# A change to a kernel

A Trainium2 kernel in raw Bass. Each change is traced through the code before it is run; then its result is given, and at the end why.

## The inputs

The reference program's inputs, by name, type and shape:

~~~text
x: float32 [16, 128, 256]
ctx_1024: float32 [16, 128, 256]
L0_attn_rkv_w: float32 [1536, 256]
L0_attn_out_w: float32 [256, 512]
L0_attn_time_decay: float32 [256]
L0_attn_time_first: float32 [256]
L0_attn_time_decay_rev: float32 [256]
L0_attn_time_first_rev: float32 [256]
L0_xattn_Wq: float32 [256, 256]
L0_xattn_bq: float32 [256]
L0_xattn_Wk: float32 [256, 256]
L0_xattn_bk: float32 [256]
L0_xattn_Wv: float32 [256, 256]
L0_xattn_bv: float32 [256]
L0_xattn_Wo: float32 [256, 256]
L0_xattn_bo: float32 [256]
L0_ffn_w_q: float32 [1024, 256]
L0_ffn_w_k: float32 [256, 256]
L0_ffn_w_v: float32 [256, 256]
L0_ffn_w_o: float32 [256, 1024]
L0_ffn_g1: float32 [256]
L0_ffn_g2: float32 [256]
L0_ffn_w_gate: float32 [8, 256]
L0_ffn_w1: float32 [8, 896, 256]
L0_ffn_w3: float32 [8, 896, 256]
L0_ffn_w2: float32 [8, 256, 896]
~~~

## The kernel

This version passes the check below. Parts that the changes do not touch are left out, as marked.

~~~python
from contextlib import ExitStack
import numpy as np
import concourse.bass as bass
from concourse import mybir
F32 = mybir.dt.float32
I32 = mybir.dt.int32
BF16 = mybir.dt.bfloat16
ALU = mybir.AluOpType
ACT = mybir.ActivationFunctionType
AX = mybir.AxisListType
P = 128
B, S, D = 16, 128, 256
TOK = B * S
DC = D // P
GROUPS, GB = 4, 4
# ... lines 16 to 22 left out
E, FFN = 8, 896
FC = FFN // P
LEVELS = 15.0
TILES = 14
NUMBERS = 3 + E
WHOLES = 2 * E
ROWS = P
BLOCKS = (2 * TOK + E * (ROWS - 1)) // ROWS
# ... lines 31 to 35 left out
EPS = 1e-5
C_ID, C_COS, C_SIN, C_MASK, C_BEFORE, C_ONES, C_HEAD = 0, 128, 256, 384, 512, 640, 768
C_IOTA, C_TOKEN, C_LANE = 776, 784, 800
C_PLACE, C_SPARE = 928, 960
C_END = 999
class Steps:
    def __init__(self, eng, sem):
        self.eng, self.sem, self.start, self.base, self.at = eng, sem, 0, 0, 0
    def did(self, ins):
        ins.then_inc(self.sem, 1)
        self.at += 1
    def wait(self):
        self.eng.wait_ge(self.sem, self.base + self.at)
    def turn(self, i, per):
        self.base, self.at = self.start + i * per, 0
    def done(self, turns, per):
        assert self.at == per, f"{self.at} steps a turn, not {per}"
        self.start += turns * per
        self.base, self.at = self.start, 0
# ... lines 55 to 60 left out
class Shared:
    def __init__(self, nc, t, out, top):
        self.nc, self.t, self.out, self.top = nc, t, out, top
        self.steps = {}
        def dram(name, shape, dt=F32):
            return nc.dram_tensor(name, shape, dt, kind="Internal").ap()
        self.numbers_d = dram("numbers_d", (NUMBERS, P, JOB))
        self.levels_d = dram("levels_d", (WHOLES, P, JOB), BF16)
# ... lines 69 to 75 stand in the diff
        self.ident = self.consts[:, C_ID:C_ID + P]
        self.magic = self.buffer(top, "magic", [1])
        self.minus_magic = self.buffer(top, "minus_magic", [1])
        self.minus_half = self.buffer(top, "minus_half", [4])
        self.logits = self.buffer(top, "logits", [B, E])
        self.ident16 = self.buffer(top, "ident16", [P], BF16)
        self.shares = self.buffer(top, "shares", [2, B])
        self.token_of = self.buffer(top, "token_of", [BLOCKS], I32)
# ... lines 84 to 90 left out
        self.row_res = [self.buffer(top, f"row_res{j}", [D]) for j in range(2)]
# ... lines 92 to 104 left out
        self.rows_in = [self.semaphore(f"rows_in{j}") for j in range(2)]
# ... lines 106 to 116 left out
        self.s_consts = self.semaphore("s_consts")
        self.s_fill = self.semaphore("s_fill")
        self.s_held = self.semaphore("s_held")
    def semaphore(self, name):
        return self.top.enter_context(self.nc.semaphore(name))
    def buffer(self, stack, name, shape, dt=F32):
        return stack.enter_context(self.nc.sbuf_tensor(name, [P] + shape, dt))
    def begin(self, sp, stage):
        sp.sem_inc(self.begun, 1)
# ... lines 126 to 136 left out
    def load_cross_weights(self, sp):
# ... lines 138 to 141 left out
        for m in range(2):
            sp.dma_start(self.bias_rows[:, m, :], t["rows"][m:m + 1, :].to_broadcast([P, D])).then_inc(self.cross_loads, 16)
    def load_cross_rows(self, sp, j, n):
        sp.dma_start(self.x_in[j][:, :], self.mixed_d[bass.ds(n * S, S), :]).then_inc(self.rows_in[j], 16)
        sp.dma_start(self.ctx_t[j][:, :, :], self.t["ctx_t"].rearrange("(c p) n -> p c n", p=P)[
            :, :, bass.ds(n * S, S)]).then_inc(self.rows_in[j], 16)
# ... lines 148 to 150 left out
    def load_attend_rows(self, sp, dst, sem, n):
        sp.dma_start(dst[:, :], self.crossed_d[bass.ds(n * S, S), :]).then_inc(sem, 16)
    def load_attend_weights(self, sp):
# ... lines 154 to 158 left out
        for m in range(2):
            sp.dma_start(self.gains[:, m, :], t["rows"][2 + m:3 + m, :].to_broadcast([P, D])).then_inc(self.attend_loads, 16)
MAX, MIN, SCALE, INV, BASE, LOW, HIGH, TMP = range(8)
# ... lines 162 to 167 left out
def group_bias(dve, st, a, spaced):
    def step(ins):
        st.did(ins)
        st.wait()
# ... lines 172 to 174 left out
    st.wait()
# ... lines 176 to 181 left out
def group_steps(dve, st, a, groups):
    def step(ins):
        st.did(ins)
        st.wait()
# ... lines 186 to 190 left out
    step(dve.scalar_tensor_tensor(out=a[:, TMP, :], in0=a[:, MIN, :], scalar=-1.0, in1=a[:, INV, :],
                                  op0=ALU.mult, op1=ALU.mult))
# ... lines 193 to 196 left out
def prep_stage(k):
# ... lines 198 to 212 left out
    TURNS = NUMBERS // 3 - 1
    DVE_TILES = 10
    def in_pipeline(emit, eng, st=None, per=None):
# ... lines 216 to 224 left out
    def sync(sp):
# ... lines 226 to 232 left out
        def element(j, n, more=True, begin=False):
# ... lines 234 to 238 left out
        for j in range(3):
            load(j, j)
            sp.sem_inc(stored[j], 16)
# ... lines 242 to 255 left out
        st = k.steps["dve"]
# ... lines 257 to 273 left out
    def scalar(act):
        def round_levels(j, n):
            act.wait_ge(scale_ready, n + 1)
            for a in range(TILES):
                last = act.activation(level[j][:, a, :], raw[j][:, a, :], ACT.Identity, bias=k.magic[:, :],
                                      scale=stat[j][:, INV, a:a + 1])
            last.then_inc(rounded, 1)
        def take_tiles(j, n, i):
            act.wait_ge(stored[j], 16 * i + 16)
            for b in range(BANKS_JOB):
                tiles = min(4, TILES - 4 * b)
                act.wait_ge(tiles_turned, n * BANKS_JOB + b + 1)
                act.copy(turned[j][:, 4 * b:4 * b + tiles, :],
                         banks[:, 4 * (j % 2) + b, 0:tiles * P].rearrange("p (a b) -> p a b", a=tiles)).then_inc(bank_read, 1)
        def element(j, n, i, more):
            if more > 1:
                round_levels((j + 2) % 3, n + 2)
            take_tiles(j, n, i)
        round_levels(0, 0)
        round_levels(1, 1)
        in_pipeline(element, act)
    def gpsimd(pool):
        def element(j, n, i, more):
            pool.wait_ge(rounded, n + 1)
            pool.sem_inc(k.s_held, 1)
            for a in range(DVE_TILES, TILES):
                last = pool.tensor_scalar(level[j][:, a, :], level[j][:, a, :], stat[j][:, LOW, a:a + 1],
                                          stat[j][:, HIGH, a:a + 1], ALU.max, ALU.min)
            last.then_inc(pool_clipped, 1)
            pool.wait_ge(clipped, n + 1)
            pool.wait_ge(pool_clipped, n + 1)
            pool.sem_inc(k.s_held, 1)
            for a in range(TILES):
                last = pool.tensor_scalar(level[j][:, a, :], level[j][:, a, :], -MAGIC,
                                          stat[j][:, SCALE, a:a + 1], ALU.add, ALU.mult)
            last.then_inc(dequantised, 1)
        pool.sem_inc(dequantised, 3)
        in_pipeline(element, pool)
# ... lines 312 to 325 left out
def mix_stage(k):
# ... lines 327 to 329 left out
    LOADS = 6
    with ExitStack() as own:
        step_decay = k.buffer(own, "step_decay", [UNITS])
        top = [k.buffer(own, f"top{p}", [GB, S + 1]) for p in range(2)]
# ... lines 334 to 363 left out
    def in_groups(emit, eng, st=None, per=None):
# ... lines 365 to 400 left out
        def project(g, u, n, wait=True):
# ... lines 402 to 423 left out
        def step(u, n, g, is_first, is_last):
            if u < 2 or not is_last:
                project(g + (u + 2) // UNITS, (u + 2) % UNITS, n + 2)
            if u == 1 and not is_first:
                copy_rows(g - 1)
                for out in (0, 1):
                    project_out(out, n - 5 + out)
            if u == 2 and not is_first:
                for out in (2, 3):
                    project_out(out, n - 6 + out)
# ... lines 434 to 440 left out
        st = k.steps["act"]
# ... lines 442 to 455 left out
        def step(u, n, g, is_first, is_last):
            if u < 2 or not is_last:
                begin((u + 2) % UNITS, n + 2)
# ... lines 459 to 466 left out
    def gpsimd(pool):
        st = k.steps["pool"]
# ... lines 469 to 487 left out
        def scale(g):
            pool.wait_ge(mix_var, g + 2)
            pool.tensor_tensor(ln_scale[:, :], ln_eps[:, :], k.minus_half[:, 0:GB], ALU.pow).then_inc(mix_scale, 1)
        def step(u, n, g, is_first, is_last):
            if u < 3 or not is_last:
                new_parts((u + 1) % UNITS, n + 1)
            add_old(u, n)
            if u == 2 and not is_first:
                scale(g - 1)
# ... lines 497 to 504 left out
    def vector(dve):
        st = k.steps["dve"]
# ... lines 507 to 555 left out
        def norm_rows(g):
            dve.wait_ge(mix_scale, g + 1)
            dve.wait_ge(mix_stored, 16 * g + 16)
            for b in range(GB):
                last = dve.tensor_scalar(k.mixed[:, b, :], rows_out[:, b, :], ln_mean[:, b, 0:1], ln_scale[:, b:b + 1],
                                         ALU.subtract, ALU.mult)
            last.then_inc(mix_normed, 1)
        def step(u, n, g, is_first, is_last):
            scans(u, n)
            if u < 2 or not is_last:
                gaps((u + 2) % UNITS, n + 2)
            if u == 3 and not is_first:
                norm_rows(g - 1)
            if u and not is_first:
                dve.wait_ge(unit_joined, n - UNITS)
            if u or not is_first:
                finish((u - 1) % UNITS, n - 1)
            if u == 2 and not is_first:
                norm(g - 1)
# ... lines 575 to 601 left out
def cross_stage(k):
# ... lines 603 to 661 left out
    LOADS = 7
    TURNS = B // 2
    TURN, QK, V, SCORES, PROBS_T, HEADS = 0, 1, 2, 3, 5, 7
    joined_read = k.semaphore("joined_read")
    def in_steps(emit, eng, st=None, per=None):
# ... lines 667 to 676 left out
        for j, n, more in ((1, B - 3, 2), (0, B - 2, 1), (1, B - 1, 0)):
# ... lines 678 to 690 left out
        def step(j, n, i, prev, more):
            if more == 2:
                sp.wait_ge(rounded, n + 1)
                k.load_whole(sp, j, n + 2)
                sp.wait_ge(v_ready, n + 1)
                sp.wait_ge(bias_added, n + 1)
                k.load_cross_rows(sp, j, n + 2)
            if more:
                store_steps(1 - j, n + 1)
            if prev:
                store(1 - j, n - 1)
            store_whole(j, n)
# ... lines 703 to 717 left out
    def tensor(pe):
# ... lines 719 to 800 left out
        def step(j, n, i, prev, more):
            def tiles(r):
                turn_whole(j, n, r, min(more, 1))
            scores(j, 1, n)
            if prev:
                turn_heads(1 - j, n - 1, 1)
            turn_probs(0, n)
            if prev:
                join(1 - j, n - 1, 1)
            if more:
                front(1 - j, n + 1, i + 1)
            tiles(0)
            sums(j, 0, n)
            tiles(1)
            turn_probs(1, n)
            if more:
                scores(1 - j, 0, n + 1)
            tiles(2)
            sums(j, 1, n)
            tiles(3)
# ... lines 821 to 825 left out
    def scalar(act):
# ... lines 827 to 833 left out
        def take_qk(j, n):
            act.wait_ge(qk_ready, n + 1)
            for c in range(DC):
                act.activation(k_t[j][:, c, :], banks[:, QK, (DC + c) * P:(DC + c + 1) * P], ACT.Identity,
                               bias=bqk[:, DC + c:DC + c + 1])
            for c in range(DC):
                last = act.activation(q_t[j][:, c, :], banks[:, QK, c * P:(c + 1) * P], ACT.Identity,
                                      bias=bqk[:, c:c + 1])
            last.then_inc(qk_read, 1)
        def soften(h, n):
            act.wait_ge(scores_read, 2 * n + h + 1)
            act.activation(probs[h][:, :, :], probs[h][:, :, :], ACT.Exp, scale=float(XK) ** -0.5).then_inc(exp_ready, 1)
# ... lines 846 to 854 left out
        def round_part(j, n, part):
# ... lines 856 to 859 left out
            for a in ROUND_PARTS[part]:
                last = act.activation(level[j][:, a, :], raw[j][:, a, :], ACT.Identity, bias=stat[j][:, BIAS, a:a + 1],
                                      scale=stat[j][:, INV, a:a + 1])
            if part == 2:
                last.then_inc(rounded, 1)
        def take_whole(j, n, r, i):
# ... lines 866 to 868 left out
            tiles = range(4 * r, min(4 * r + 4, TILES))
            act.copy(whole_t[j][:, tiles.start:tiles.stop, :], banks[:, TURN, 0:len(tiles) * P].rearrange(
                "p (a b) -> p a b", a=len(tiles))).then_inc(whole_read, 1)
        def step(j, n, i, prev, more):
            def tiles(r):
                take_whole(j, n, r, i + 1 - j if prev else 0)
            if prev:
                back(1 - j, n - 1)
            collect(0, n)
            soften(1, n)
            if more:
                take_x(1 - j, n + 1)
            if more:
                round_part(1 - j, n + 1, 0)
                take_qk(1 - j, n + 1)
            tiles(0)
            if more:
                round_part(1 - j, n + 1, 1)
            tiles(1)
            collect(1, n)
            tiles(2)
            if more:
                round_part(1 - j, n + 1, 2)
            tiles(3)
            if more:
                soften(0, n + 1)
# ... lines 895 to 901 left out
    def gpsimd(pool):
        pool.wait_ge(k.begun, k.begins["cross"])
        pool.wait_ge(k.cross_loads, 16 * LOADS)
# ... lines 905 to 915 left out
        def scale(j, n):
            pool.wait_ge(cross_var, n + 1)
            pool.tensor_tensor(ln[j][:, 9:10], ln[j][:, 8:9], k.minus_half[:, 0:1], ALU.pow).then_inc(cross_scale, 1)
        def make_whole(j, n):
            pool.wait_ge(clipped, n + 1)
            pool.sem_inc(k.s_held, 1)
# ... lines 922 to 925 left out
        def step(j, n, i, prev, more):
            make_whole(j, n)
            if prev:
                scale(1 - j, n - 1)
            if more:
                add_bias(1 - j, n + 1, i + 1, not prev)
                spread_keys(1 - j, 0, n + 1)
                spread_keys(1 - j, 1, n + 1)
# ... lines 934 to 938 left out
    def vector(dve):
        st = k.steps["dve"]
# ... lines 941 to 944 left out
        def peaks(h, n):
# ... lines 946 to 948 left out
            st.wait()
            dve.wait_ge(probs_turned, 4 * n + 2 * h + 2)
            dve.tensor_tensor(probs[h][:, :, :], chunk, wide(peak[h][:, :], S), ALU.subtract).then_inc(scores_read, 1)
        def normalise(j, n):
# ... lines 953 to 955 left out
            st.wait()
# ... lines 957 to 964 left out
        def join_norm(j, n, i):
            dve.wait_ge(cross_scale, n + 1)
            dve.wait_ge(k.cross_stored[j], 16 * i + 16)
            dve.tensor_scalar(crossed[j][:, :], joined[j][:, :], ln[j][:, 6:7], ln[j][:, 9:10],
                              ALU.subtract, ALU.mult).then_inc(cross_normed, 1)
# ... lines 970 to 981 left out
        def step(j, n, i, prev, more):
            clip(j, n)
            peaks(1, n)
            if more:
                steps_of(1 - j, n + 1, i + 1 if prev else 0)
            if prev:
                join_stats(1 - j, n - 1)
            if more:
                take_values(1 - j, n + 1)
            if more == 2:
                range_of(j, n + 2, i + 2 - j)
            if more:
                peaks(0, n + 1)
            normalise(j, n)
            if prev:
                join_norm(1 - j, n - 1, i)
        dve.wait_ge(k.begun, k.begins["cross"])
        dve.wait_ge(k.cross_loads, 16 * LOADS)
        dve.sem_inc(joined_read, 1)
        dve.sem_inc(heads_ready, 1)
# ... lines 1002 to 1012 left out
        join_norm(1, B - 1, TURNS - 1)
        st.done(1, st.at)
    return sync, tensor, vector, scalar, gpsimd
def attend_stage(k):
    nc, t, banks = k.nc, k.t, k.banks
    weights, gate_w, gains = k.attend_w, k.gate_w, k.gains
    QKV = (QH + 2 * KVH) * HD
# ... lines 1020 to 1026 stand in the diff
    with ExitStack() as own:
        squares = [k.buffer(own, f"squares{a}", [D]) for a in range(2)]
        rms = [k.buffer(own, f"rms{a}", [3]) for a in range(2)]
        xn = k.buffer(own, "xn", [D])
        xn_t = k.buffer(own, "xn_t", [DC, S])
# ... lines 1032 to 1037 left out
        q_turn = k.buffer(own, "q_turn", [QH, S])
        k_turn = k.buffer(own, "k_turn", [KVH, S])
        probs = k.buffer(own, "att_probs", [QH, S])
        low_peak = k.buffer(own, "low_peak", [QH])
        total = k.buffer(own, "att_total", [QH])
        share = k.buffer(own, "att_share", [QH])
        probs_turn = k.buffer(own, "probs_turn", [QH, S])
        o_turn = k.buffer(own, "o_turn", [QH, S])
        hidden = [k.buffer(own, f"hidden{j}", [D]) for j in range(2)]
        normed = [k.buffer(own, f"normed{j}", [D]) for j in range(2)]
        hn_turn = k.buffer(own, "hn_turn", [DC, S])
        parts = [k.buffer(own, f"normed_parts{j}", [3, D], BF16) for j in range(2)]
        rest = k.buffer(own, "normed_rest", [D])
    names = ("xn_var xn_scale xn_ready xn_turned xn_t_ready kv_ready q_ready roped_q q_rot_ready kv_scaled "
             "kv_rounded k_rot_ready q_turned q_t_ready k_turned k_t_ready scores2 masked peaked exped share_ready probs_ready probs_turned2 "
             "probs_t2 o_summed o_t_ready hidden_ready hn_var hn_scale hn_ready residual_ready hn_turned hn_t_ready logits_ready parts_ready").split()
    s = {n: k.semaphore(n) for n in names}
# ... lines 1055 to 1060 stand in the diff
    HALF_HD = HD // 2
    def in_steps(emit, eng, st=None, per=None):
        for n in range(3):
            emit(n % 2, n, (n - 1) // 2, n, 3)
        if st:
            st.done(1, st.at)
        with eng.Fori(0, TURNS - 3) as i:
# ... lines 1068 to 1073 left out
        for j, n, more in ((1, B - 3, 2), (0, B - 2, 1), (1, B - 1, 0)):
            emit(j, n, (n - 1) // 2, 2, more)
    def sync(sp):
# ... lines 1077 to 1080 left out
        def load_expert(j, n, i):
            sp.dma_start(k.levels[:, bass.ds(n, 1), :].rearrange("p o a -> p (o a)"),
                         k.levels_d[bass.ds(n, 1)].rearrange("o p a -> (o p) a")).then_inc(k.expert_loads, 16)
            sp.dma_start(k.down[:, bass.ds(n, 1), :].rearrange("p o a -> p (o a)"),
                         k.numbers_d[bass.ds(i + 3, 1), :, j * (JOB // 2):(j + 1) * (JOB // 2)].rearrange("o p a -> (o p) a")).then_inc(k.expert_loads, 16)
        def element(j, n, i, rows=True, res=True):
            load_expert(j, n, i)
            sp.wait_ge(s["parts_ready"], n + 3)
# ... lines 1089 to 1094 stand in the diff
                load_row(1 - j, n + 5)
        sp.dma_start(k.level_steps[:, :, :, :].rearrange("p m f c -> p m (f c)"),
# ... lines 1097 to 1102 stand in the diff
            for j in range(2):
                element(j, 2 * i + j, i)
        for n in range(B - 6, B):
            element(n % 2, n, n // 2, n + 5 < B, n + 2 < B)
        for j in range(2):
            sp.wait_ge(attend_stored[j], 16 * TURNS + 16)
    def tensor(pe):
        pe.wait_ge(k.begun, k.begins["attend"])
        pe.wait_ge(k.attend_loads, 16 * LOADS)
# ... lines 1112 to 1179 left out
        def step(j, n, i, prev, more):
            scores(n)
            if prev == 2:
                turn_hn(j, n - 2)
            if more:
                project_kv(n + 1)
            if prev == 2:
                route(n - 2)
            if more:
                project_q(n + 1)
            if more >= 2:
                turn_x(n + 2)
            if prev:
                join(n - 1)
            turn_probs(n)
            if more:
                for m in range(2):
                    turn_q(n + 1, m, more >= 2)
            for m in range(KVH):
                sums(j, n, m)
                if more and m == 0:
                    turn_k(n + 1)
# ... lines 1202 to 1214 left out
    def scalar(act):
        act.wait_ge(k.begun, k.begins["attend"])
        act.wait_ge(k.attend_loads, 16 * LOADS)
# ... lines 1218 to 1220 left out
        def round_kv(n):
            act.wait_ge(s["kv_scaled"], n + 1)
            for a in range(2 * KVH):
                part = banks[:, KV, a * HD:(a + 1) * HD]
                last = act.activation(part, part, ACT.Identity,
                                      bias=kv_stat[:, LOW, a:a + 1], scale=kv_stat[:, INV, a:a + 1])
# ... lines 1227 to 1231 left out
        def take_k(n):
            act.wait_ge(s["k_turned"], n + 1)
            act.copy(k_turn[:, :, :], banks[:, KV, 0:KVH * S].rearrange("p (a s) -> p a s", a=KVH)).then_inc(
# ... lines 1235 to 1253 left out
        def take_logits(n):
            act.wait_ge(s["logits_ready"], n + 1)
            act.copy(k.logits[:, bass.ds(n, 1), :], banks[:, TURN:TURN + 1, D:D + E]).then_inc(k.logits_read, 1)
        def step(j, n, i, prev, more):
            if prev == 2:
                take_hn(n - 2)
                take_logits(n - 2)
            soften(n)
            if more:
                round_kv(n + 1)
            if more >= 2:
                take_x(n + 2)
            take_probs(n)
            if more:
                for m in range(2):
                    take_q(n + 1, m)
            for m in range(KVH):
                take_outputs(n, m)
                if more and m == 0:
                    take_k(n + 1)
        act.sem_inc(k.logits_read, 1)
# ... lines 1275 to 1285 left out
    def gpsimd(pool):
        st = k.steps["pool"]
        pool.wait_ge(k.begun, k.begins["attend"])
        pool.wait_ge(k.attend_loads, 16 * LOADS)
        def rotate(n, m):
            heads = slice(4 * m, 4 * m + 4)
            pool.wait_ge(s["roped_q"], 2 * n + m + 1)
            pool.tensor_tensor(q_rot[:, heads, :], q_rot[:, heads, :], q_sin[:, heads, :],
                               ALU.add).then_inc(s["q_rot_ready"], 1)
# ... lines 1295 to 1304 stand in the diff
            st.did(pool.tensor_copy(parts[j][:, 0, :], normed[j][:, :]))
            st.wait()
            st.did(pool.tensor_tensor(rest[:, :], normed[j][:, :], parts[j][:, 0, :], ALU.subtract))
            st.wait()
            pool.sem_inc(k.s_held, 1)
            st.did(pool.tensor_copy(parts[j][:, 1, :], rest[:, :]))
            st.wait()
            pool.tensor_tensor(parts[j][:, 2, :], rest[:, :], parts[j][:, 1, :], ALU.subtract).then_inc(s["parts_ready"], 1)
        def step(j, n, i, prev, more):
            pool.wait_ge(s["share_ready"], n + 1)
            pool.tensor_tensor(probs[:, :, :], probs[:, :, :], wide(share[:, :], S), ALU.mult).then_inc(s["probs_ready"], 1)
            if more:
                for m in range(2):
                    rotate(n + 1, m)
            if prev:
                scale(1, "hn", n - 1)
# ... lines 1321 to 1327 stand in the diff
        scale(0, "xn", 1)
        for m in range(2):
            rotate(0, m)
# ... lines 1331 to 1337 stand in the diff
        st = k.steps["dve"]
        dve.wait_ge(k.begun, k.begins["attend"])
        dve.wait_ge(k.attend_loads, 16 * LOADS)
        cos, sin = k.consts[:, C_COS:C_COS + HD], k.consts[:, C_SIN:C_SIN + HD]
        mask = k.consts[:, C_MASK:C_MASK + S]
        def mean_square(a, rows, name):
            st.did(dve.tensor_tensor_reduce(squares[a][:, :], rows, rows, 1.0, 0.0, ALU.mult, ALU.add, rms[a][:, 0:1]))
            st.wait()
            dve.tensor_scalar(rms[a][:, 1:2], rms[a][:, 0:1], 1.0 / D, EPS, ALU.mult, ALU.add).then_inc(s[name + "_var"], 1)
# ... lines 1347 to 1367 left out
        def kv_stats(n):
# ... lines 1369 to 1373 left out
            st.wait()
            st.did(dve.tensor_tensor(a[:, TMP, :], a[:, MAX, :], a[:, MIN, :], ALU.subtract))
            st.wait()
            st.did(dve.tensor_scalar(a[:, SCALE, :], a[:, TMP, :], 1e-5, 1.0 / LEVELS, ALU.max, ALU.mult))
            st.wait()
            st.did(dve.reciprocal(a[:, INV, :], a[:, SCALE, :]))
            st.wait()
            st.did(dve.scalar_tensor_tensor(out=a[:, TMP, :], in0=a[:, MIN, :], scalar=-1.0, in1=a[:, INV, :],
                                            op0=ALU.mult, op1=ALU.mult))
            st.wait()
            st.did(dve.tensor_scalar(a[:, BASE, :], a[:, TMP, :], 0.0, LEVELS, ALU.max, ALU.min))
            st.wait()
            dve.tensor_scalar(a[:, LOW, :], a[:, BASE, :], MAGIC, None, ALU.add).then_inc(s["kv_scaled"], 1)
        def kv_scale(j, n):
# ... lines 1388 to 1391 left out
            st.wait()
# ... lines 1393 to 1396 left out
        def rotate_k(j, n):
            keys = kvq[j][:, 0:KVH, :]
            st.wait()
# ... lines 1400 to 1406 left out
            st.wait()
            dve.tensor_tensor(k_rot[:, :, :], k_rot[:, :, :], k_sin[:, :, :], ALU.add).then_inc(s["k_rot_ready"], 1)
        def mask_scores(n):
# ... lines 1410 to 1412 left out
            dve.scalar_tensor_tensor(out=probs[:, :, :], in0=banks[:, Q:Q + 2, :].rearrange("p m (a d) -> p (m a) d", a=4),
                                     scalar=float(HD) ** -0.5, in1=each(mask, QH), op0=ALU.mult, op1=ALU.add).then_inc(s["masked"], 1)
# ... lines 1415 to 1419 left out
        def h_stats(j, n, i):
# ... lines 1421 to 1424 left out
            st.wait()
# ... lines 1426 to 1430 left out
        def step(j, n, i, prev, more):
            mask_scores(n)
            if prev and more >= 2:
                x_norm(j, n + 2)
            if more:
                kv_stats(n + 1)
            shares(n)
            if more:
                for m in range(2):
                    rotate_q(n + 1, m)
                kv_scale(1 - j, n + 1)
                rotate_k(1 - j, n + 1)
            if prev:
                h_stats(1 - j, n - 1, i)
            if more == 3:
                x_stats(1 - j, n + 3, i + 2)
            if prev:
                h_norm(1 - j, n - 1)
# ... lines 1449 to 1465 left out
def route_stage(k):
    nc, t, banks = k.nc, k.t, k.banks
    with ExitStack() as own:
# ... lines 1469 to 1479 left out
        before = k.buffer(own, "before", [E, B])
        per_expert = k.buffer(own, "per_expert", [6, E])
        place = k.buffer(own, "place", [B, E])
        hit = [k.buffer(own, f"hit{m}", [B, E]) for m in range(2)]
        sums = k.buffer(own, "place_sums", [2, B])
        lane = k.buffer(own, "lane", [2, B])
# ... lines 1486 to 1492 stand in the diff
    second_ready = k.semaphore("second_ready")
    second_exped = k.semaphore("second_exped")
    chosen_ready = k.semaphore("chosen_ready")
    counted = k.semaphore("counted")
    blocks_hit = k.semaphore("blocks_hit")
# ... lines 1498 to 1501 left out
    k.tokens_ready = k.semaphore("tokens_ready")
    NEED, BLOCKS_E, UPTO_E, BEGIN, TOTAL, SHIFT = range(6)
    OF_PLACE = banks[:, 1, 0:3 * BLOCKS]
    TOKENS, SHARES, TAKEN = (banks[:, 1, a * BLOCKS:(a + 1) * BLOCKS] for a in range(3))
# ... lines 1506 to 1508 left out
    def tensor(pe):
# ... lines 1510 to 1512 left out
        pe.matmul(ALL, k.consts[:, C_ONES:C_ONES + P], flat, start=True, stop=True).then_inc(counted, 1)
# ... lines 1514 to 1520 left out
    def scalar(act):
        act.wait_ge(second_ready, 1)
        act.activation(second[:, :], peak[:, 1, :], ACT.Exp).then_inc(second_exped, 1)
    def gpsimd(pool):
        for m in range(2):
            pool.wait_ge(blocks_hit, m + 1)
            for times, of in enumerate((k.consts[:, C_PLACE + m * B:C_PLACE + (m + 1) * B], k.shares[:, m, :])):
                last = pool.tensor_tensor(block_hit[:, m, :, times, :], block_hit[:, m, :, 2, :], wide(of, BLOCKS), ALU.mult)
            last.then_inc(numbers_ready, 1)
    def vector(dve):
        st = k.steps["dve"]
        iota = each(k.consts[:, C_IOTA:C_IOTA + E], B)
        def step(ins):
            st.did(ins)
            st.wait()
# ... lines 1536 to 1547 left out
        step(dve.scalar_tensor_tensor(out=other[:, :, :], in0=chosen[0][:, :, :], scalar=LOWEST, in1=less[:, :, :],
                                      op0=ALU.mult, op1=ALU.add))
        choose(1, other[:, :, :])
        dve.tensor_tensor(both[:, :, :], chosen[0][:, :, :], chosen[1][:, :, :], ALU.add).then_inc(chosen_ready, 1)
        dve.sem_inc(second_ready, 1)
# ... lines 1553 to 1568 left out
        step(dve.scalar_tensor_tensor(out=a[:, SHIFT, :], in0=a[:, BEGIN, :], scalar=float(ROWS), in1=before[:, :, 0],
                                      op0=ALU.mult, op1=ALU.subtract))
# ... lines 1571 to 1577 left out
        step(dve.scalar_tensor_tensor(out=lane[:, :, :], in0=block_of[:, :, :], scalar=-float(ROWS), in1=sums[:, :, :],
                                      op0=ALU.mult, op1=ALU.add))
# ... lines 1580 to 1583 left out
        for m in range(2):
            dve.tensor_tensor(row_hit[:, m, :, :], wide(lane[:, m, :], ROWS), each(lanes, B), ALU.is_equal).then_inc(hits_ready, 1)
# ... lines 1586 to 1588 left out
        step(dve.tensor_copy(k.step_pairs[:, :, 0, :], k.level_steps[:, :, :, 0]))
        step(dve.tensor_tensor(passed[:, :, :], wide(blocks, E), each(a[:, UPTO_E, :], BLOCKS), ALU.is_ge))
        step(dve.tensor_reduce(block_sum[:, 0, :], passed[:, :, :], AX.X, ALU.add))
# ... lines 1592 to 1599 stand in the diff
        step(dve.tensor_tensor(target[:, :], target[:, :], TOKENS, ALU.add))
        dve.tensor_copy(k.target_of[:, :], target[:, :]).then_inc(k.tokens_ready, 1)
        st.done(1, st.at)
    return sync, tensor, vector, scalar, gpsimd
def experts_stage(k):
    nc, t, banks = k.nc, k.t, k.banks
    with ExitStack() as own:
        target = [k.buffer(own, f"expert_target{j}", [1], I32) for j in range(2)]
        share = [k.buffer(own, f"expert_share{j}", [1]) for j in range(2)]
        token = [k.buffer(own, f"token{j}", [1], I32) for j in range(2)]
        steps = [k.buffer(own, f"expert_steps{j}", [2, 2, FC]) for j in range(2)]
        rows = [k.buffer(own, f"expert_rows{j}", [3 * DC, P], BF16) for j in range(2)]
# ... lines 1612 to 1617 left out
    rows_in = [k.semaphore(f"expert_rows_in{j}") for j in range(2)]
    steps_ready = k.semaphore("expert_steps_ready")
    target_ready = k.semaphore("target_ready")
    k.scattered = scattered = [k.semaphore(f"scattered{j}") for j in range(2)]
# ... lines 1622 to 1626 left out
    silu_ready = k.semaphore("silu_ready")
# ... lines 1628 to 1631 left out
    TURNS = BLOCKS // 2
    assert BLOCKS % 2
    AHEAD = 4
    def in_steps(emit, eng, st=None, per=None):
# ... lines 1636 to 1660 left out
    def tensor(pe):
# ... lines 1662 to 1668 left out
        def up_product(j, n, f, expert):
            at, before = bank(j, f)
# ... lines 1671 to 1687 left out
        def step(j, n, i, prev, more):
            expert = expert_of(n)
            last_expert = expert_of(n - 1) if prev else None
            pe.wait_ge(parts_ready, n + 1)
            for f in range(FC):
                up_product(j, n, f, expert)
                if prev:
                    down_product(1 - j, n - 1, f, last_expert)
                if more and f == 2:
                    turn(1 - j, n + 1, i + 1 if prev else 0)
# ... lines 1698 to 1706 left out
    def scalar(act):
# ... lines 1708 to 1710 left out
        def first_chunk(j, n, f):
            act.wait_ge(up_summed, FC * n + f + 1)
            at, _ = bank(j, f)
            act.copy(chunk[slot(j, f)][:, :, :], halves(at)[:, :, 0, :]).then_inc(chunk_ready, 1)
        def soften(j, n, f):
            act.wait_ge(gate_ready, FC * n + f + 1 + AHEAD)
            act.activation(silu[slot(j, f)][:, :], gate[slot(j, f)][:, 0, :], ACT.Silu,
                           scale=steps[j][:, 0, 0, f:f + 1]).then_inc(silu_ready, 1)
        def take_y(j, n):
            act.wait_ge(y_summed, n + 1)
            act.wait_ge(target_ready, n + 1)
            act.activation(y[j][:, :], banks[:, Y + j, 0:D], ACT.Copy, scale=share[j][:, :]).then_inc(y_ready, 1)
        def step(j, n, i, prev, more):
            act.wait_ge(steps_ready, n + 1)
            for f in range(FC):
                first_chunk(j, n, f)
                if f:
                    soften(j, n, f - 1)
                if more and f == 4:
                    take_rows(1 - j, n + 1)
            soften(j, n, FC - 1)
            if prev:
                take_y(1 - j, n - 1)
        act.wait_ge(k.tokens_ready, 2)
        act.wait_ge(k.expert_loads, 16 * 4 * E)
        act.sem_inc(y_ready, 2)
# ... lines 1737 to 1739 left out
    def vector(dve):
        def second_chunk(j, n, f):
# ... lines 1742 to 1744 left out
            at, _ = bank(j, f)
# ... lines 1746 to 1754 left out
        def step(j, n, i, prev, more):
            dve.wait_ge(steps_ready, n + 1)
            for f in range(FC):
                second_chunk(j, n, f)
                if f:
                    multiply(j, n, f - 1)
            multiply(j, n, FC - 1)
        dve.sem_inc(gate_ready, AHEAD)
        in_steps(step, dve)
    def gpsimd(pool):
        st = k.steps["pool"]
        def gather(j, n, begin=False):
# ... lines 1767 to 1769 left out
            st.wait()
            pool.sem_inc(k.s_held, 1)
            pool.indirect_dma_start(out=rows[j][:, :, :].rearrange("p a s -> p (a s)"), out_offset=None, in_=k.normed_d,
                                    in_offset=bass.IndirectOffsetOnAxis(ap=token[j][:, :], axis=0)).then_inc(rows_in[j], 16)
        def take_steps(j, n, begin=False):
# ... lines 1775 to 1777 left out
            pool.tensor_copy(steps[j][:, :, :, :].rearrange("p m a f -> p m (a f)"),
                             step_pairs[:, bass.ds(2 * expert, 2), :]).then_inc(steps_ready, 1)
        def aim(j, n, i):
            if not (isinstance(i, int) and i == 0):
                pool.wait_ge(scattered[j], 16 * i)
# ... lines 1783 to 1794 stand in the diff
            if more == 2:
# ... lines 1796 to 1886 stand in the diff
def decoder_layer(nc, t, out):
    with ExitStack() as top:
        k = Shared(nc, t, out, top)
        stages = [stage(k) for stage in STAGES]
        steps = {eng: k.semaphore(f"{eng}_steps") for eng in ("dve", "act", "pool")}
        block = top.enter_context(nc.Block())
        @block.sync
        def _(sp):
            sp.dma_start(k.consts[:, :], t["constants"]).then_inc(k.s_consts, 16)
            sp.wait_ge(k.s_consts, 16)
# ... lines 1897 to 1899 left out
        def _(pe):
            pe.wait_ge(k.s_consts, 16)
# ... lines 1902 to 1904 left out
        def _(dve):
# ... lines 1906 to 1908 left out
            dve.memset(k.minus_half[:, :], -0.5).then_inc(k.s_fill, 1)
            dve.wait_ge(k.s_consts, 16)
# ... lines 1911 to 1913 left out
        def _(act):
            k.steps["act"] = Steps(act, steps["act"])
            act.wait_ge(k.s_consts, 16)
# ... lines 1917 to 1920 left out
        def _(pool):
            k.steps["pool"] = Steps(pool, steps["pool"])
            pool.wait_ge(k.s_consts, 16)
# ... lines 1924 to 1926 left out
def shape_constants():
# ... lines 1928 to 1933 left out
    c[:, C_COS:C_COS + HD] = np.cos(angle)
    c[:, C_SIN:C_SIN + HD] = np.sin(angle) * np.where(np.arange(HD) < HD // 2, -1, 1)
    c[:, C_MASK:C_MASK + S] = np.where(i[:, None] >= i[None, :], 0.0, MASKED)
    c[:, C_BEFORE:C_BEFORE + P] = i[:, None] < i[None, :]
    c[:, C_ONES:C_ONES + P] = 1.0
    c[:, C_HEAD:C_HEAD + QUAD] = i[:, None] // XK % QUAD == np.arange(QUAD)[None, :]
    c[:, C_IOTA:C_IOTA + E] = np.arange(E)
# ... lines 1941 to 1948 stand in the diff
             L0_xattn_Wv, L0_xattn_bv, L0_xattn_Wo, L0_xattn_bo, L0_ffn_w_q, L0_ffn_w_k, L0_ffn_w_v, L0_ffn_w_o,
             L0_ffn_g1, L0_ffn_g2, L0_ffn_w_gate, L0_ffn_w1, L0_ffn_w3, L0_ffn_w2):
    def columns(*vectors):
        return np.concatenate([v.reshape(-1, P) for v in vectors]).T
    qkv = np.concatenate([L0_ffn_w_q, L0_ffn_w_k, L0_ffn_w_v])
    tiles = [qkv.reshape(-1, P, DC, P).transpose(1, 2, 0, 3).reshape(P, -1, P),
# ... lines 1955 to 1990 left out
~~~

## The check

Each version is built for the chip and then run in the instruction-level simulator with its race detector on. The run must end, and the outputs must be finite and agree with the reference within bounds. A version can fail by a data race, a semaphore race, a deadlock, NaN or inf, wrong values, a read of memory that it has not written, or a refusal by the build. The simulator fills memory that was never written with NaN and refuses most reads of bytes that still belong to an earlier tile.

## Change 1, to the kernel above

~~~diff
--- before.py
+++ after.py
@@ -69,7 +69,7 @@
         self.steps_d = dram("steps_d", (WHOLES, P, TILES))
         self.mixed_d = dram("mixed_d", (TOK, D))
         self.crossed_d = dram("crossed_d", (TOK, D))
-        self.chosen_d = dram("chosen_d", (2 * TOK + BLOCKS * ROWS, D))
+        self.summed_d = dram("summed_d", (TOK + ROWS, D))
         self.normed_d = dram("normed_d", (TOK, 3 * D), BF16)
         self.banks = top.enter_context(nc.psum_tensor("banks", [P, 8, 512], F32))
         self.consts = self.buffer(top, "consts", [C_END])
@@ -1020,7 +1020,7 @@
     k.levels = k.buffer(k.top, "levels", [2 * E, JOB], BF16)
     k.down = k.buffer(k.top, "down", [2 * E, JOB // 2])
     k.level_steps = k.buffer(k.top, "level_steps", [2 * E, FC, DC])
-    k.residual = k.buffer(k.top, "residual", [B, D])
+    residual = [k.buffer(k.top, f"residual{j}", [D]) for j in range(2)]
     k.step_pairs = k.buffer(k.top, "step_pairs", [2 * E, 2, FC])
     k.expert_loads = k.semaphore("expert_loads")
     k.steps_loaded = k.semaphore("steps_loaded")
@@ -1055,6 +1055,7 @@
     k.logits_read = k.semaphore("logits_read")
     row_in, row_res, row_loaded, res_loaded = k.row_in, k.row_res, k.row_loaded, k.res_loaded
     attend_stored = [k.semaphore(f"attend_stored{j}") for j in range(2)]
+    k.summed_in = summed_in = [k.semaphore(f"summed_in{j}") for j in range(2)]
     LOADS, TURNS = 6, B // 2
     TURN, Q, KV, PROBS_T, Q_T = 0, 1, 3, 4, 6
     MAX, MIN, SCALE, INV, BASE, LOW, HIGH, TMP = range(8)
@@ -1089,6 +1090,7 @@
             sp.dma_start(k.normed_d[bass.ds(n * S, S), :], parts[j][:, :, :].rearrange("p a d -> p (a d)")).then_inc(
                 attend_stored[j], 16)
             sp.wait_ge(s["residual_ready"], n + 1)
+            sp.dma_start(k.summed_d[bass.ds(n * S, S), :], residual[j][:, :]).then_inc(summed_in[j], 16)
             if res:
                 k.load_attend_rows(sp, row_res[j], res_loaded[j], n + 2)
             if rows:
@@ -1097,6 +1099,9 @@
                      k.steps_d.rearrange("m p a -> p m a")).then_inc(k.steps_loaded, 16)
         for j in range(2):
             sp.sem_inc(attend_stored[j], 16)
+        sp.wait_ge(k.s_consts, 16)
+        sp.dma_start(k.summed_d[TOK:TOK + ROWS, :], k.consts[:, 0:D]).then_inc(summed_in[0], 16)
+        sp.sem_inc(summed_in[1], 16)
         for n in range(2, 5):
             load_row(n % 2, n)
         with sp.Fori(0, (B - 6) // 2) as i:
@@ -1295,10 +1300,10 @@
         def scale(a, name, n):
             pool.wait_ge(s[name + "_var"], n + 1)
             pool.tensor_tensor(rms[a][:, 2:3], rms[a][:, 1:2], k.minus_half[:, 0:1], ALU.pow).then_inc(s[name + "_scale"], 1)
-        def add_input(j, n):
+        def add_input(j, n, i):
             pool.wait_ge(s["hn_ready"], n + 1)
-            pool.tensor_tensor(k.residual[:, bass.ds(n, 1), :].rearrange("p o d -> p (o d)"), hidden[j][:, :], row_res[j][:, :],
-                               ALU.add).then_inc(s["residual_ready"], 1)
+            pool.wait_ge(summed_in[j], 16 * i + 16)
+            pool.tensor_tensor(residual[j][:, :], hidden[j][:, :], row_res[j][:, :], ALU.add).then_inc(s["residual_ready"], 1)
         def split(j, n, i):
             pool.wait_ge(attend_stored[j], 16 * i + 16)
             pool.sem_inc(k.s_held, 1)
@@ -1321,7 +1326,7 @@
             if more == 3:
                 scale(0, "xn", n + 3)
             if prev:
-                add_input(1 - j, n - 1)
+                add_input(1 - j, n - 1, i)
                 split(1 - j, n - 1, i)
         pool.sem_inc(s["parts_ready"], 2)
         scale(0, "xn", 0)
@@ -1331,7 +1336,7 @@
         scale(0, "xn", 2)
         in_steps(step, pool, st, 2 * 3)
         scale(1, "hn", B - 1)
-        add_input(1, B - 1)
+        add_input(1, B - 1, TURNS - 1)
         split(1, B - 1, TURNS - 1)
         st.done(1, st.at)
     def vector(dve):
@@ -1486,7 +1491,6 @@
         block_of = k.buffer(own, "block_of", [2, B])
         row_hit = k.buffer(own, "row_hit", [2, B, ROWS])
         block_hit = k.buffer(own, "block_hit", [2, B, 3, BLOCKS])
-        empty = k.buffer(own, "empty", [BLOCKS])
         target = k.buffer(own, "target", [BLOCKS])
         passed = k.buffer(own, "passed", [BLOCKS, E])
         block_sum = k.buffer(own, "block_sum", [2, BLOCKS])
@@ -1592,8 +1596,7 @@
         step(dve.tensor_scalar(block_sum[:, 1, :], block_sum[:, 0, :], float(E - 1), None, ALU.min))
         dve.tensor_copy(k.block_expert[:, :], block_sum[:, 1, :]).then_inc(k.blocks_ready, 1)
         dve.wait_ge(tokens_summed, 1)
-        step(dve.tensor_scalar(empty[:, :], TOKENS, float(TOK), float(TOK), ALU.is_ge, ALU.mult))
-        dve.tensor_tensor(k.token_of[:, :], TOKENS, empty[:, :], ALU.subtract).then_inc(k.tokens_ready, 1)
+        dve.tensor_copy(k.token_of[:, :], TOKENS).then_inc(k.tokens_ready, 1)
         dve.tensor_copy(k.share_of[:, :], SHARES)
         step(dve.tensor_scalar(target[:, :], TAKEN, -1.0, 1.0, ALU.mult, ALU.add))
         step(dve.tensor_tensor(target[:, :], target[:, :], k.consts[:, C_SPARE:C_SPARE + BLOCKS], ALU.mult))
@@ -1783,12 +1786,14 @@
             pool.wait_ge(y_ready, n + 1)
             pool.tensor_copy(target[j][:, :], k.target_of[:, bass.ds(n, 1)])
             pool.tensor_copy(share[j][:, :], k.share_of[:, bass.ds(n, 1)]).then_inc(target_ready, 1)
-        def scatter(j, n):
+        def scatter(j, n, i):
             pool.wait_ge(y_ready, n + 3)
             pool.wait_ge(target_ready, n + 1)
+            if j == 1 or not (isinstance(i, int) and i == 0):
+                pool.wait_ge(scattered[1 - j], 16 * i + 16 * j)
             pool.sem_inc(k.s_held, 1)
-            pool.indirect_dma_start(out=k.chosen_d, out_offset=bass.IndirectOffsetOnAxis(ap=target[j][:, :], axis=0),
-                                    in_=y[j][:, :], in_offset=None).then_inc(scattered[j], 16)
+            pool.indirect_dma_start(out=k.summed_d, out_offset=bass.IndirectOffsetOnAxis(ap=target[j][:, :], axis=0),
+                                    in_=y[j][:, :], in_offset=None, compute_op=ALU.add).then_inc(scattered[j], 16)
         def step(j, n, i, prev, more):
             if more:
                 take_steps(1 - j, n + 1, not prev)
@@ -1796,91 +1801,81 @@
                 gather(j, n + 2)
             if prev:
                 aim(1 - j, n - 1, i)
-                scatter(1 - j, n - 1)
+                if not more:
+                    aim(j, n, i + 1 - j)
+                scatter(1 - j, n - 1, i)
         step_pairs = k.step_pairs[:, :, :, :].rearrange("p m a f -> p m (a f)")
         pool.wait_ge(k.tokens_ready, 1)
         gather(0, 0, True)
         gather(1, 1, True)
+        for j in range(2):
+            pool.wait_ge(k.summed_in[j], 16 * (1 + B // 2))
         pool.wait_ge(k.tokens_ready, 2)
         take_steps(0, 0, True)
         in_steps(step, pool, st, 2)
-        aim(0, BLOCKS - 1, TURNS)
-        scatter(0, BLOCKS - 1)
+        scatter(0, BLOCKS - 1, TURNS)
     return sync, tensor, vector, scalar, gpsimd
 def finish_stage(k):
     nc, t = k.nc, k.t
-    GROUP = 4
+    GROUP = 2
     N_GROUPS = B // GROUP
     with ExitStack() as own:
-        moe = k.buffer(own, "finish_moe", [2, B, D])
-        stats = [k.buffer(own, f"finish_stats{j}", [GROUP, 6]) for j in range(2)]
-        mean = [k.buffer(own, f"finish_mean{j}", [GROUP, 2]) for j in range(2)]
-        eps = [k.buffer(own, f"finish_eps{j}", [GROUP]) for j in range(2)]
-        scale = [k.buffer(own, f"finish_scale{j}", [GROUP]) for j in range(2)]
-    moe_in = [k.semaphore(f"finish_moe_in{g}") for g in range(N_GROUPS)]
-    first_added = k.semaphore("finish_first_added")
+        rows = k.buffer(own, "finish_rows", [B, D])
+        stats = k.buffer(own, "finish_stats", [B, 6])
+        mean = k.buffer(own, "finish_mean", [B, 2])
+        eps = k.buffer(own, "finish_eps", [B])
+        minus_mean = k.buffer(own, "finish_minus_mean", [B])
+        scale = k.buffer(own, "finish_scale", [B])
+        bias = k.buffer(own, "finish_bias", [B])
+    LOADS = 4
+    sums_in = [k.semaphore(f"finish_sums_in{m}") for m in range(LOADS)]
     finish_var = k.semaphore("finish_var")
     finish_scale = k.semaphore("finish_scale")
     finish_normed = k.semaphore("finish_normed")
     finish_stored = k.semaphore("finish_stored")
-    h = k.residual
     def tiles(g):
         return slice(GROUP * g, GROUP * (g + 1))
+    def dram_rows(of, at):
+        return of[at.start * P:at.stop * P, :].rearrange("(b p) n -> p b n", p=P)
     def sync(sp):
         for j in range(2):
             sp.wait_ge(k.scattered[j], 16 * len(range(j, BLOCKS, 2)))
-        for g in range(N_GROUPS):
-            for m in range(2):
-                sp.dma_start(moe[:, m, tiles(g), :], k.chosen_d[m * TOK + g * GROUP * P:m * TOK + (g + 1) * GROUP * P, :].rearrange(
-                    "(b p) n -> p b n", p=P)).then_inc(moe_in[g], 16)
+        for m in range(LOADS):
+            at = slice(B // LOADS * m, B // LOADS * (m + 1))
+            sp.dma_start(rows[:, at, :], dram_rows(k.summed_d, at)).then_inc(sums_in[m], 16)
         for g in range(N_GROUPS):
             sp.wait_ge(finish_normed, g + 1)
-            sp.dma_start(k.out[g * GROUP * P:(g + 1) * GROUP * P, :].rearrange("(b p) n -> p b n", p=P),
-                         moe[:, 1, tiles(g), :]).then_inc(finish_stored, 16)
+            sp.dma_start(dram_rows(k.out, tiles(g)), rows[:, tiles(g), :]).then_inc(finish_stored, 16)
         sp.wait_ge(finish_stored, 16 * N_GROUPS)
-    def gpsimd(pool):
-        def add_first(g):
-            pool.wait_ge(moe_in[g], 32)
-            pool.tensor_tensor(moe[:, 0, tiles(g), :], moe[:, 0, tiles(g), :], moe[:, 1, tiles(g), :],
-                               ALU.add).then_inc(first_added, 1)
-        add_first(0)
-        for g in range(N_GROUPS):
-            if g + 1 < N_GROUPS:
-                add_first(g + 1)
-            pool.wait_ge(finish_var, g + 1)
-            pool.tensor_tensor(scale[g % 2][:, :], eps[g % 2][:, :], k.minus_half[:, 0:GROUP], ALU.pow).then_inc(finish_scale, 1)
     def vector(dve):
         st = k.steps["dve"]
-        def norm_stats_of(g):
-            j = g % 2
-            dve.wait_ge(first_added, g + 1)
-            st.did(dve.tensor_tensor(h[:, tiles(g), :], h[:, tiles(g), :], moe[:, 0, tiles(g), :], ALU.add))
-            st.wait()
-            for a in range(GROUP):
-                last = dve.bn_stats(stats[j][:, a, :], h[:, GROUP * g + a, :])
+        for g in range(N_GROUPS):
+            dve.wait_ge(sums_in[GROUP * g * LOADS // B], 16)
+            for b in range(GROUP * g, GROUP * (g + 1)):
+                last = dve.bn_stats(stats[:, b, :], rows[:, b, :])
             st.did(last)
             st.wait()
-            for a in range(GROUP):
-                last = dve.bn_aggr(mean[j][:, a, :], stats[j][:, a, :])
+            for b in range(GROUP * g, GROUP * (g + 1)):
+                last = dve.bn_aggr(mean[:, b, :], stats[:, b, :])
             st.did(last)
             st.wait()
-            dve.tensor_scalar(eps[j][:, :], mean[j][:, :, 1], EPS, None, ALU.add).then_inc(finish_var, 1)
-        def norm_rows(g):
-            j = g % 2
-            dve.wait_ge(finish_scale, g + 1)
-            for a in range(GROUP):
-                last = dve.tensor_scalar(moe[:, 1, GROUP * g + a, :], h[:, GROUP * g + a, :], mean[j][:, a, 0:1],
-                                         scale[j][:, a:a + 1], ALU.subtract, ALU.mult)
+            dve.tensor_scalar(eps[:, tiles(g)], mean[:, tiles(g), 1], EPS, None, ALU.add).then_inc(finish_var, 1)
+            dve.tensor_scalar(minus_mean[:, tiles(g)], mean[:, tiles(g), 0], -1.0, None, ALU.mult).then_inc(finish_var, 1)
+        st.done(1, st.at)
+    def gpsimd(pool):
+        st = k.steps["pool"]
+        for g in range(N_GROUPS):
+            pool.wait_ge(finish_var, 2 * g + 2)
+            st.did(pool.tensor_tensor(scale[:, tiles(g)], eps[:, tiles(g)], k.minus_half[:, 0:GROUP], ALU.pow))
+            st.wait()
+            pool.tensor_tensor(bias[:, tiles(g)], minus_mean[:, tiles(g)], scale[:, tiles(g)], ALU.mult).then_inc(finish_scale, 1)
+    def scalar(act):
+        for g in range(N_GROUPS):
+            act.wait_ge(finish_scale, g + 1)
+            for b in range(GROUP * g, GROUP * (g + 1)):
+                last = act.activation(rows[:, b, :], rows[:, b, :], ACT.Identity, bias=bias[:, b:b + 1], scale=scale[:, b:b + 1])
             last.then_inc(finish_normed, 1)
-        norm_stats_of(0)
-        for g in range(N_GROUPS):
-            if g + 1 < N_GROUPS:
-                norm_stats_of(g + 1)
-            norm_rows(g)
-        st.done(1, st.at)
     def tensor(pe):
-        pass
-    def scalar(act):
         pass
     return sync, tensor, vector, scalar, gpsimd
 STAGES = (prep_stage, mix_stage, cross_stage, attend_stage, route_stage, experts_stage, finish_stage)
@@ -1941,8 +1936,8 @@
     c[:, C_TOKEN:C_TOKEN + B] = i[:, None] + P * np.arange(B)[None, :]
     c[:, C_LANE:C_LANE + P] = i
     for m in range(2):
-        c[:, C_PLACE + m * B:C_PLACE + (m + 1) * B] = i[:, None] + P * np.arange(B)[None, :] + m * TOK
-    c[:, C_SPARE:C_SPARE + BLOCKS] = 2 * TOK + i[:, None] + P * np.arange(BLOCKS)[None, :]
+        c[:, C_PLACE + m * B:C_PLACE + (m + 1) * B] = i[:, None] + P * np.arange(B)[None, :]
+    c[:, C_SPARE:C_SPARE + BLOCKS] = TOK + i[:, None]
     return c
 def laid_out(x, ctx_1024, L0_attn_rkv_w, L0_attn_out_w, L0_attn_time_decay, L0_attn_time_first,
              L0_attn_time_decay_rev, L0_attn_time_first_rev, L0_xattn_Wq, L0_xattn_bq, L0_xattn_Wk, L0_xattn_bk,
~~~

### Trace

1. Hunks in order.
   - `chosen_d` becomes `summed_d` of (TOK+ROWS, D) = 2176 x 256.
   - `k.residual` [16, 256] becomes two `residual` buffers of [256].
   - Two semaphores `summed_in` are added.
   - The sync queue of attend stores each residual tile to `summed_d`, and consts columns 0:256 to rows 2048:2176.
   - `add_input` gets `i` and a wait.
   - Route drops `empty`; `token_of` is copied from `TOKENS`.
   - The expert scatter becomes an accumulating DMA with a wait on the other slot's semaphore. The last `aim` moves up, and two waits on `summed_in` are added.
   - Finish is rewritten: `rows`, statistics per tile, pool forms scale and bias, scalar normalises.
   - `C_PLACE` loses `m * TOK`; `C_SPARE` becomes TOK + lane.

2. Is every row of `summed_d` written before it is added to? Tiles n = 0..15 cover rows 0..2047 through `k.summed_d[bass.ds(n * S, S), :]`. The spare store covers 2048..2175 from `k.consts[:, 0:D]`, which is identity plus cosines: finite and loaded under `s_consts`. Full cover.

3. Slot reuse of `residual[j]`. The start gives `summed_in[0]` 16 by the spare DMA and `summed_in[1]` 16 by `sem_inc`.
   - n=0, i=0 waits for 16, which only the spare store can supply, because store 0 needs `residual_ready` from this very add.
   - n=2, i=1 waits for 32 = spare + store 0.
   - n=8, i=4 waits for 80 = 1 + four stores.
   - n=15, `TURNS - 1` = 7, waits for 128 = 16 + stores 1, 3, .., 13.

   At each wait everything issued on that semaphore must have landed, so no partial counts from two DMAs can mislead it.

4. Can that wait deadlock attend? The store of n-2 needs `parts_ready` n+1, reached after `split(n-2)` (2 seeded, plus n-1), and `residual_ready` n-1. Both come from an earlier pool step. `split(n)` already waits on `attend_stored[j]`, raised by a DMA of the same sync element, so the new store adds only the next instruction on that queue. The row_res reload still follows `residual_ready`. The reuse guard of `hidden` is left out, but its reader still signals the same semaphore.

5. Route numbers. A taken lane gets TOKENS = token, now in 0..2047, because `C_PLACE` no longer adds 2048 for the second choice; that is why the subtraction could go. An empty lane sums to 0, so its gather reads token 0, a valid row. The target is `(1 - TAKEN) * C_SPARE + TOKENS`: the token when taken, 2048 + lane when empty, at most 2175. In bounds. `tokens_ready` still gets two increments in the same order, and `st.done(1, st.at)` absorbs the lost step.

6. Are indices repeated within one accumulating DMA? The Trainium skill's DMA page says a repeated row keeps only one addend. One block holds one expert, and a token picks two different experts (`choose(1, other...)` follows a mask of the first), so taken rows are distinct. Empty lanes take TOK + lane, distinct too. Casting is absent: y and `summed_d` are fp32, and the issuer is gpsimd, the only queue that page allows for an accumulate.

7. Across DMAs the same page says an accumulate must wait for the earlier one's semaphore. BLOCKS = 5112 // 128 = 39, TURNS = 19. The existing `aim` shows that i is block // 2.
   - Block 0: no wait, correct as nothing precedes it.
   - Block 1 (j=1, i=0): `scattered[0]` >= 16, block 0 done.
   - Block 2 (j=0, i=1): `scattered[1]` >= 16, block 1 done.
   - Block 21 (j=1, i=10): 176 = eleven even scatters, 0..20.
   - Block 38 (i=19): `scattered[1]` >= 304 = nineteen odd scatters, 1..37.

   So at most one accumulate is in flight. Before the first, the pool waits for `16 * (1 + B // 2)` = 144 on each `summed_in`, which is the seed plus eight stores.

8. The moved `aim`. In the last step n=38, j=0, i=18, `aim(0, 38, 19)` precedes `scatter(1, 37, 18)`. Its waits are `scattered[0]` >= 304, that is even scatters 0..36, issued by the step before; and `y_ready` >= 39 = 2 + y of blocks 0..36, available from scalar's step 37. Scatter 37 then needs `y_ready` 40 and `target_ready` 38, both independent of block 38. Scatter 38 needs 41, from the trailing `take_y`, which needs `target_ready` 39, raised by this aim. No cycle. The middle of the experts' `in_steps` is left out; its i is fixed by the unchanged `aim` call.

9. Finish, loads. The sync queue waits for `scattered` at 320 and 304, so all sums have landed and the experts' buffers, which finish may overlay, have been consumed on the way to the last y. Load m covers tiles 4m..4m+3. Group g waits on `sums_in[2*g*4//16]` = g//2: groups 0 and 1 use load 0, group 7 (tiles 14, 15) uses load 3. It matches.

10. Finish, chain. DVE raises `finish_var` twice per group; the pool waits for 2, 4, .., 16. The `eps` and `minus_mean` columns are per group and never reused. Scale is separated from its pool reader by `st.did` and `st.wait`. Could the pool count be stale, since experts ends without `st.done`? `base + at` keeps counting while no `turn` intervenes, and `done` in a loop resets base to the total; the experts' gather relies on the same sum. The loop helper itself is left out.

11. Scalar overwrites `rows[:, b, :]` only after `finish_scale`, which follows the group's `bn_stats` through `finish_var`. Identity gives x*scale - mean*scale, with per-partition operands as in `take_qk` and `round_part`. Sync stores after `finish_normed` g+1 and waits for 128 in the end. `minus_half[:, 0:2]` lies inside its four columns.

12. Space and semaphores. The residual drops from 16 KiB to 2 KiB and the finish rows from 32 KiB to 16 KiB. Semaphores: five removed, six added, net one. The total cannot be formed from the printed lines.

13. Weighing: no fault was followed to the end. The riskiest new access is the accumulating scatter on rows that another block may be updating; `pool.wait_ge(scattered[1 - j], 16 * i + 16 * j)` closes it, and the 144 wait closes the initial stores. What remains is the unseen pool step count and total of semaphores. The forecast is that the version passes.

Verdict before the run: it passes the check (chance of passing: 84 in 100).

### Result

The version passed the check. It also gave the right result on a Trainium2 chip.

## Why change 1 passed

A near version failed with a data race:

~~~text
RaceCondition: Single-core race (core 0)
WRITE(block_hit) without proper synchronization with prior op READ(residual1) that updates summed_in1 to 144, but this WRITE only waited on summed_in1 >= 128. The prior op is SDMA packets on HWDGE queue of SP (qSPDynamicHW) engines 0,1,2,3,4,5,6,7,8,9,10,11,12,13,14,15 (#243 on engine 0).
Prior Instruction I-540 :  SP DMACopy wait:S[residual_ready]>=16 out=[dt.float32@summed_d_set+491520:[[256, 128], [1, 256]]] in=[dt.float32@residual1_set:[[256, 128], [1, 256]]] queue=qSPDynamicHW mode=Copy oob_is_err=True cce_op=AluOpType.bypass single_packet=False ant_dge_precooked=True  update:S[summed_in1]+=16
[cut]
~~~

From that version to this one:

~~~diff
--- before.py
+++ after.py
@@ -1021,4 +1021,5 @@
     k.down = k.buffer(k.top, "down", [2 * E, JOB // 2])
     k.level_steps = k.buffer(k.top, "level_steps", [2 * E, FC, DC])
+    residual = [k.buffer(k.top, f"residual{j}", [D]) for j in range(2)]
     k.step_pairs = k.buffer(k.top, "step_pairs", [2 * E, 2, FC])
     k.expert_loads = k.semaphore("expert_loads")
@@ -1041,5 +1042,4 @@
         total = k.buffer(own, "att_total", [QH])
         share = k.buffer(own, "att_share", [QH])
-        residual = [k.buffer(own, f"residual{j}", [D]) for j in range(2)]
         probs_turn = k.buffer(own, "probs_turn", [QH, S])
         o_turn = k.buffer(own, "o_turn", [QH, S])
~~~

The easiest break is the lifetime of `residual`. Attend's last store, `sp.dma_start(k.summed_d[bass.ds(n * S, S), :], residual[j][:, :])` for n = 15, still reads the buffer after the pool has moved on. Attend's sync queue closes with waits on `attend_stored[j]` only. The wait for that store, `pool.wait_ge(k.summed_in[j], 16 * (1 + B // 2))` = 144, stands in the experts stage, after route.

This version allocates with `k.buffer(k.top, f"residual{j}", [D])`, so no later stage takes those bytes. The near version used `own`, whose space route can reuse. Its message shows exactly that: route's write of `block_hit` against I-540's read of `residual1`. That write was ordered only behind `summed_in1` >= 128, the value of `add_input` for n = 15 (16 seeded plus seven stores), while the store raises it to 144. The cut message does not name the writing instruction. The deciding rule comes from the message and the code: a compute instruction may overwrite a DMA's source only once that DMA is known complete, here by its own full count of 144.

Accumulates stay one at a time through `pool.wait_ge(scattered[1 - j], 16 * i + 16 * j)`; the DMA page of the Trainium skill says an unordered accumulate can be lost. Removing that wait: not run.

The trace in hindsight. The forecast was right. One clause is false: step 8 calls `y_ready` 40 independent of block 38, but scalar's step 38 runs `take_y(1 - j, n - 1)` for block 37 only after its `soften` calls for block 38. It does not depend on the aim of block 38, so the finding of no cycle stands, and the run ended. Step 7 decided the arithmetic risk: the 304 and 144 counts recount correctly, and at most one accumulate is in flight.

The trace has a gap. Step 3 follows `residual` only inside attend, and step 12 counts its bytes (16 KiB to 2 KiB). Neither asks who may reuse the buffer after attend while the store that brings `summed_in[1]` to 144 is pending. `k.top` closes that, and the trace never cites it.

Steps 6 (the body of `choose`), 8 (the middle of experts' `in_steps`), 10 (the loop helper) and 12 (space and semaphore totals) rested partly on left-out lines. The pass settles those doubts for this build.

To carry over. When a change adds a DMA that reads a stage's buffer, find where that DMA is first known complete, as by a wait for its full semaphore count; if that comes after a compute instruction of the next stage may overwrite the space, the buffer must outlive the stage or the DMA must be known complete ahead of that reuse, as by moving the wait.
